# A change to a kernel

A Trainium2 kernel in raw Bass. Each change is traced through the code before it is run; then its result is given, and at the end why.

## The inputs

The reference program's inputs, by name, type and shape:

~~~text
L0_attn_x: float32 [16, 512, 256]
L0_attn_Wq: float32 [512, 256]
L0_attn_Wkv_down: float32 [64, 256]
L0_attn_Wk_up: float32 [512, 64]
L0_attn_Wv_up: float32 [512, 64]
L0_attn_Wo: float32 [256, 512]
L0_ffn_w_gate: float32 [704, 256]
L0_ffn_w_up: float32 [704, 256]
L0_ffn_w_down: float32 [256, 704]
~~~

## The kernel

This version passes the check below. Parts that the changes do not touch are left out, as marked.

~~~python
from contextlib import ExitStack
import concourse.bass as bass
from concourse import mybir
ALU = mybir.AluOpType
ACT = mybir.ActivationFunctionType
AX = mybir.AxisListType
F32 = mybir.dt.float32
F32R = mybir.dt.float32r
U32 = mybir.dt.uint32
P = 128
BLOCK = 16
EXPONENT = 0x7F800000
MAGIC = 1.5 * 2.0 ** 22
LEAST_SCALE = 1e-12
SHRINK = 1.0 + 2.0 ** -22
LN_EPS = 1e-5
SCALE_STEPS = 4
ROUND_STEPS = 3
class At:
    def __init__(self, c, k=0, i=None):
        self.c, self.k, self.i = c, k, i
    def plus(self, d):
        return At(self.c + d, self.k, self.i)
    def over(self, n):
        return At(self.c // n, self.k // n, self.i)
    def times(self, n, d=0):
        return At(self.c * n + d, self.k * n, self.i)
    def value(self):
        return self.c if self.i is None else self.i * self.k + self.c
    def n(self, per=1, add=0):
        return self.times(per, add).value()
    def any(self, per=1, add=0):
        return self.i is not None or self.c * per + add > 0
    def within(self, n):
        return self.i is not None or 0 <= self.c < n
def transformer_layer(nc, x, Wq, Wkv_down, Wk_up, Wv_up, Wo, w_gate, w_up, w_down, out):
    B, T, D = x.shape
    R = Wkv_down.shape[0]
    HD = Wq.shape[0]
    DH = 64
    H = HD // DH
    I = w_gate.shape[0]
    PAIRS = H // 2
    QH = 4
    CH = T // P
    KD = D // P
    HALF = I // 2
    IB = [(a, min(P, HALF - a)) for a in range(0, HALF, P)]
    NB = len(IB)
    SLOTS = B * H
    assert R == DH == 64 and H == 2 * CH and T == 512 and KD == 2 and HALF % BLOCK == 0 and NB == 3
    assert B % 2 == 0 and B >= 6
    with ExitStack() as ctx:
        def sb(name, shape, dt=F32):
            return ctx.enter_context(nc.sbuf_tensor(name, shape, dt))
        def sem(name):
            return ctx.enter_context(nc.semaphore(name))
# ... lines 58 to 62 left out
        xt_lo = sb("xt_lo", [P, 2, 2 * KD, T], F32R)
        lat = sb("lat", [P, 2, T], F32R)
        lat1 = sb("lat1", [R + 1, 2, T], F32R)
        lat_tok = sb("lat_tok", [P, 2, CH, P], F32R)
        lat_tok_lo = sb("lat_tok_lo", [P, 2, CH, R], F32R)
        q_hi = sb("q_hi", [P, QH, T], F32R)
        q_lo = sb("q_lo", [R + 1, QH, T], F32R)
        with nc.sbuf_tensor("weights_in", [P, 3 * CH * T], F32) as stage:
            pflat = stage[:, :]
        probs = sb("probs", [P, CH, T])
        probs_hi = sb("probs_hi", [P, CH, T], F32R)
        probs_lo = sb("probs_lo", [P, CH, T], F32R)
        raw = sb("raw", [P, 2, T])
        inv_b = sb("inv_b", [R, 2, T])
        on = sb("on", [P, T])
        on_hi = sb("on_hi", [P, PAIRS, T], F32R)
        on_lo = sb("on_lo", [P, PAIRS, T], F32R)
        hid = sb("hid", [P, 2, HALF])
        hq = sb("hq", [P, 2, NB * P])
        ht_hi = sb("ht_hi", [P, 2, NB, P], F32R)
        ht_lo = sb("ht_lo", [P, 2, NB, P], F32R)
        h_norm = sb("h_norm", [P, HALF])
        x_norm = sb("x_norm", [P, D])
        NBH, NBX = HALF // BLOCK, D // BLOCK
# ... lines 87 to 98 left out
        ident = sb("ident", [P, P])
        row_max = sb("row_max", [P, 2, CH])
        neg_max = sb("neg_max", [CH, 2, P], F32R)
        den = sb("den", [32, 2, T // 32])
        inv_den = sb("inv_den", [32, 2, T // 32])
        stats = sb("stats", [P, 2, 6])
        mean_var = sb("mean_var", [P, 2, 2])
        rstd = sb("rstd", [P, 2, 2])
        minus_half = sb("minus_half", [P, 1])
        inv_rows = nc.dram_tensor("inv_rows", (2, T), F32).ap()
        aflat = acc[:, :, :, :].rearrange("p a b c -> p (a b c)")
        NR = -(-I // P)
        gate_w = pflat[:, 0:NR * D].rearrange("p (n d) -> p n d", d=D)
# ... lines 112 to 116 left out
        wv_bd = pflat[:, o1:o1 + PAIRS * P].rearrange("p (n r) -> p n r", r=P)
        up_w = aflat[:, 0:NR * D].rearrange("p (n d) -> p n d", d=D)
        latw = aflat[:, NR * D:NR * D + D]
        wq_w = raw[:, :, :].rearrange("p a (b d) -> p (a b) d", d=D)
        wo_w = x_in[:, 1, :, :].rearrange("p (n a) d -> p n (a d)", n=KD)
        o1 += PAIRS * P
        wo_t = pflat[:, o1:o1 + PAIRS * D].rearrange("p (n d) -> p n d", d=D)
        def psum(name):
            return ctx.enter_context(nc.psum_tensor(name, [P, 512], F32))
        mx = [psum("mx0"), psum("mx1")]
        st = [psum("st0"), psum("st1")]
        po = psum("po")
        m0, m1, m2 = psum("m0"), psum("m1"), psum("m2")
# ... lines 130 to 132 left out
        ones_ready = sem("ones_ready")
# ... lines 134 to 158 left out
        ltok_part = sem("ltok_part")
        ltok_done = sem("ltok_done")
# ... lines 161 to 166 left out
        neg_done = sem("neg_done")
        neg_placed = [sem(f"neg_placed{b}") for b in range(2)]
        st_psum = sem("st_psum")
        exp_hi_done = sem("exp_hi_done")
        exp_done = sem("exp_done")
        p_lo_pool = sem("p_lo_pool")
        p_lo_dve = sem("p_lo_dve")
        pv_done = sem("pv_done")
        raw_done = sem("raw_done")
        den_moved = sem("den_moved")
        inv_done = sem("inv_done")
        inv_stored = sem("inv_stored")
        inv_spread = sem("inv_spread")
        on_done = sem("on_done")
        on_hi_done = sem("on_hi_done")
        on_lo_done = sem("on_lo_done")
        gate_psum = sem("gate_psum")
        up_psum = sem("up_psum")
# ... lines 185 to 191 left out
        hq_done = sem("hq_done")
# ... lines 193 to 197 left out
        wov_psum = sem("wov_psum")
        out_done = sem("out_done")
        out_stored = [[sem(f"out_stored{b}{j}") for j in range(2)] for b in range(2)]
        def next_chunk(t):
            n = t.plus(11).over(2)
            return n if t.c % 2 and n.within(B * CH) else None
        def norm_chunk(t):
            return next_chunk(t.plus(1))
        def q_pair(t):
            m = t.plus(3).over(2)
            return m if t.c % 2 and m.within(B * PAIRS) else None
        def lat_seq(t):
            s = t.over(H).plus(1)
            return s if t.c % H == 4 and s.within(B) else None
        def ltok_seq(t):
            s = t.over(H).plus(1)
            return s if t.c % H == 6 and s.within(B) else None
        def wov_half(t):
            s = t.over(H).plus(-1)
            m = s.times(2, t.c % H - 3)
            return m if t.c % H in (3, 4) and m.within(B * 2) else None
        LEAD = [At(c) for c in range(-12, 0)]
        TAIL = [At(SLOTS + c) for c in range(6)]
        def lead_slots(slot):
            for t in LEAD:
                slot(t)
        def all_slots(eng, slot):
            for c in range(2 * H):
                slot(At(c))
            with eng.Fori(1, B // 2 - 1) as i:
                for c in range(2 * H):
                    slot(At(c, 2 * H, i))
            for c in range(SLOTS - 2 * H, SLOTS):
                slot(At(c))
            for t in TAIL:
                slot(t)
        def early_jobs():
            yield ("lat", None, P, KD * P, wl_hi[:, :, :].rearrange("p k c -> p (k c)"),
                   wl_lo[:, :, :].rearrange("p k c -> p (k c)"), 1.0)
            for k in range(KD):
                yield ("qk", k, P, H * R, wqk_hi[:, k, :], wqk_lo[:, k, :], DH ** -0.5)
            for m in range(0, PAIRS, 2):
                yield ("wo_t", m, P, 2 * D, wo_t[:, m:m + 2, :].rearrange("p a d -> p (a d)"), None, 1.0)
            for m in range(0, PAIRS, 2):
                yield ("ov", m, P, 2 * D, wov_hi[:, m:m + 2, :].rearrange("p a d -> p (a d)"),
                       wov_lo[:, m:m + 2, :].rearrange("p a d -> p (a d)"), 1.0)
        def late_jobs():
            for w, off in ((gate_w, 0), (up_w, I)):
                for n in range(0, NR, 4):
                    for k in range(KD):
                        rows = min(4 * P, I - n * P)
                        a = off + n * P
                        yield ("gu", (w, k, n, rows), P, rows, wgu_hi[:, k, a:a + rows], wgu_lo[:, k, a:a + rows], 1.0)
            for j in range(2):
                for n, (a, w) in enumerate(IB):
                    yield ("down", (j * HALF + a, w), w, D, wd_hi[0:w, j, n, :], wd_lo[0:w, j, n, :], 0.5)
        spare = aflat[:, (NR + 1) * D:(NR + 1) * D + 8 * NBH].rearrange("p (r k b) -> p r k b", r=2, k=4)
        w_small = [h_small[:, 0, :, :], h_small[:, 1, :, :], spare[:, 0, :, :], spare[:, 1, :, :]]
        def w_set(n):
            return h_norm if n % 2 == 0 else on
        EARLY = list(early_jobs())
        JOBS = EARLY + list(late_jobs())
        WBANKS = [st[0], st[1], po, m0]
        LOWS = [sum(job[5] is not None for job in JOBS[:n]) for n in range(len(JOBS) + 1)]
        def lead_work(t):
            i = t.c + len(LEAD)
            quants = (min(2 * i, len(WQUANT)), min(2 * i + 2, len(WQUANT)))
            last = [0] * 7 + [len(EARLY)] + [len(EARLY) + 8] * 2 + [len(JOBS)] * 2
            return range(*quants), range(last[i - 1] if i else 0, last[i])
        WQUANT = []
# ... lines 268 to 273 left out
        def _(sp):
            def load_x(s, c):
                if s.i is None and s.c == 1 and c == 0:
                    sp.wait_ge(w_psum, len(EARLY))
                if s.i is None and s.c >= 2:
                    sp.wait_ge(down_taken, s.plus(-2).n(H, 2 * c + 1))
                sp.dma_start(x_in[:, s.c % 2, c, :], x[s.value(), c * P:(c + 1) * P, :]).then_inc(x_loaded[s.c % 2][c], 16)
# ... lines 281 to 295 left out
                                 src.rearrange("(n u p) r -> u p n r", u=2, p=DH)[u]).then_inc(w_loaded, 16)
            sp.dma_start(down_w, w_down.rearrange("(n p) i -> p n i", p=P)).then_inc(f_loaded[2], 16)
            def slot(t):
                u = t.plus(-2)
                if u.within(SLOTS):
                    sp.wait_ge(raw_done, u.n(1, 1))
                    sp.dma_start(den[:, u.c % 2, :], raw[R:R + 1, u.c % 2, :]).then_inc(den_moved, 16)
                u = t.plus(1)
                if u.within(SLOTS):
                    sp.wait_ge(neg_done, u.n(1, 1))
                    sp.dma_start(q_lo[R:R + 1, u.c % QH, :].bitcast(F32), neg_max[:, u.c % 2, :].bitcast(F32)).then_inc(neg_placed[u.c % 2], 16)
                u = t.plus(-2)
                if u.within(SLOTS):
                    sp.wait_ge(inv_done, u.n(1, 1))
                    sp.dma_start(inv_rows[u.c % 2].rearrange("(p j) -> p j", p=32), inv_den[:, u.c % 2, :]).then_inc(inv_stored, 16)
                m = wov_half(t.plus(-1))
                if m is not None:
                    s, j = m.over(2), m.c % 2
                    if t.i is None:
                        sp.wait_ge(out_done, m.n(1, 1))
                    sp.dma_start(out[s.value(), j * 2 * P:(j + 1) * 2 * P, :].rearrange("(c p) d -> p c d", p=P),
                                 acc[:, s.c % 2, 2 * j:2 * j + 2, :]).then_inc(out_stored[s.c % 2][j], 16)
                s = t.plus(-3).over(H).plus(2)
                if t.c % 2 and s.plus(-1).within(B - 1):
                    load_x(s, (t.c - 3) % H // 2)
                if u.within(SLOTS):
                    sp.wait_ge(inv_stored, u.n(16, 16))
                    sp.dma_start(inv_b[:, u.c % 2, :], inv_rows[u.c % 2:u.c % 2 + 1, :].broadcast_to([R, T])).then_inc(inv_spread, 16)
            lead_slots(slot)
            all_slots(sp, slot)
            for b in range(2):
# ... lines 327 to 329 left out
        def _(pool):
# ... lines 331 to 336 left out
            def blocks(ap):
                return ap.rearrange("p (b e) -> p b e", e=BLOCK)
            def times_blocks(dst, src, per_block):
                rows, cols = src.shape
                return pool.tensor_tensor(blocks(dst), blocks(src),
                                          per_block.unsqueeze(2).broadcast_to([rows, cols // BLOCK, BLOCK]), ALU.mult)
            def weight_norm(q):
                w, rows, cols = WQUANT[q]
                if q >= 2:
                    pool.wait_ge(wq_done, q - 1)
                pool.wait_ge(w_scales, SCALE_STEPS * (q + 1))
                times_blocks(w_set(q)[0:rows, 0:cols], w[0:rows, :], w_small[q % 4][0:rows, 3, 0:cols // BLOCK]).then_inc(w_norm_done, 1)
            def weights(t, half):
                for q in lead_work(t)[0][half:half + 1]:
                    w, rows, cols = WQUANT[q]
                    if q == 0:
                        weight_norm(0)
                    if q + 1 < len(WQUANT):
                        weight_norm(q + 1)
                    ratio = w_set(q)[0:rows, 0:cols]
                    pool.wait_ge(w_round, ROUND_STEPS * (q + 1))
                    pool.tensor_tensor(ratio, ratio, hid[0:rows, q % 2, 0:cols], ALU.subtract).then_inc(w_grid, 1)
                    pool.wait_ge(w_grid, q + 1)
                    times_blocks(w[0:rows, :], ratio, w_small[q % 4][0:rows, 1, 0:cols // BLOCK]).then_inc(wq_done, 1)
            def probs_low(t, kc):
                if t.within(SLOTS):
                    pool.wait_ge(exp_done, t.n(CH, kc + 1))
                    if t.any(CH, kc + 1 - CH):
                        pool.wait_ge(pv_done, t.n(CH, kc + 1 - CH))
                    pool.tensor_tensor(probs_lo[:, kc, :], probs[:, kc, :], probs_hi[:, kc, :].bitcast(F32),
                                       ALU.subtract).then_inc(p_lo_pool, 1)
            def slot(t):
                u = t.plus(-3)
                if u.within(SLOTS):
                    v, m = u.c % 2, u.over(2)
                    pool.wait_ge(inv_spread, u.n(16, 16))
                    if m.any():
                        pool.wait_ge(on_hi_done, m.n())
                    if m.any():
                        pool.wait_ge(on_lo_done, m.n())
                    if v and t.within(SLOTS):
                        pool.wait_ge(p_lo_pool, t.n(CH - 1))
                    elif v:
                        pool.wait_ge(p_lo_pool, SLOTS * (CH - 1))
                        if t.c > SLOTS:
                            pool.wait_ge(hq_done, SLOTS)
                            pool.wait_ge(on_done, u.n())
                    pool.tensor_tensor(on[v * R:(v + 1) * R, :], raw[0:R, v, :], inv_b[:, v, :], ALU.mult).then_inc(on_done, 1)
                    if v:
                        pool.wait_ge(on_done, u.n(1, 1))
                w = t.plus(-1)
                if w.within(SLOTS):
                    pool.wait_ge(h_round, w.n(ROUND_STEPS, ROUND_STEPS))
# ... lines 390 to 406 left out
                                       ALU.pow).then_inc(rstd_step, 1)
                if t.i is None and t.c < 0:
                    weights(t, 0)
                probs_low(t, 0)
                if t.within(SLOTS):
                    if t.any():
                        pool.wait_ge(hq_done, t.n())
                    pool.wait_ge(h_scales, t.n(SCALE_STEPS, SCALE_STEPS))
                    times_blocks(h_norm[:, :], hid[:, t.c % 2, :], h_small[:, t.c % 2, 3, :]).then_inc(h_norm_done, 1)
                probs_low(t, 1)
                if n is not None:
                    if n.any():
                        pool.wait_ge(xq_done, n.n())
                    pool.wait_ge(x_scales, n.n(SCALE_STEPS, SCALE_STEPS))
                    times_blocks(x_norm[:, :], xn[:, n.c % 2, :], x_small[:, n.c % 2, 3, :]).then_inc(x_norm_done, 1)
                if t.i is None and t.c < 0:
                    weights(t, 1)
                probs_low(t, 2)
                if u.within(SLOTS) and u.c % 2:
                    m = u.over(2)
                    pool.wait_ge(on_hi_done, m.n(1, 1))
                    if m.over(PAIRS).any(2):
                        pool.wait_ge(wov_psum, m.over(PAIRS).n(2))
                    pool.tensor_tensor(on_lo[:, m.c % PAIRS, :], on[:, :], on_hi[:, m.c % PAIRS, :].bitcast(F32),
                                       ALU.subtract).then_inc(on_lo_done, 1)
            lead_slots(slot)
            all_slots(pool, slot)
        @block.scalar
        def _(act):
            def jobs(numbers):
                for n in numbers:
                    _, _, rows, cols, hi, _, factor = JOBS[n]
                    act.wait_ge(w_psum, n + 1)
                    act.activation(hi, WBANKS[n % 4][0:rows, 0:cols], ACT.Copy, scale=factor).then_inc(w_hi_done, 1)
            def slot(t):
                def exp(kc):
                    if t.within(SLOTS):
                        act.wait_ge(st_psum, t.n(CH, kc + 1))
                        if t.any(CH, kc + 1 - CH):
                            act.wait_ge(pv_done, t.n(CH, kc + 1 - CH))
                        act.activation(probs_hi[:, kc, :], st[kc % 2][:, :], ACT.Exp).then_inc(exp_hi_done, 1)
                        if kc == CH - 1 and t.any():
                            act.wait_ge(p_lo_dve, t.n())
                        elif kc < CH - 1 and t.any(CH - 1, kc + 2 - CH):
                            act.wait_ge(p_lo_pool, t.n(CH - 1, kc + 2 - CH))
                        act.activation(probs[:, kc, :], st[kc % 2][:, :], ACT.Exp).then_inc(exp_done, 1)
                if t.within(SLOTS):
                    act.wait_ge(gate_psum, t.n(1, 1))
                    if t.any(1, -1):
# ... lines 456 to 467 left out
                                   ACT.Copy).then_inc(ht_hi_done, 1)
                exp(0)
                exp(1)
                u = t.plus(-1)
                if u.within(SLOTS):
                    act.wait_ge(pv_done, u.n(CH, CH))
                    if u.any(1, -1):
                        act.wait_ge(on_done, u.n(1, -1))
                    act.activation(raw[:, u.c % 2, :], po[:, :], ACT.Copy).then_inc(raw_done, 1)
                exp(2)
                exp(3)
                s = lat_seq(t)
# ... lines 480 to 495 left out
                    act.wait_ge(xt_psum, n.n(1, 1))
                    act.activation(xt_hi[:, b, :, c * P:(c + 1) * P], m2[:, :].rearrange("p (k q) -> p k q", k=2 * KD),
                                   ACT.Copy).then_inc(xt_hi_done, 1)
                s = ltok_seq(t)
                if s is not None:
                    act.wait_ge(ltok_psum, s.n(1, 1))
                    act.activation(lat_tok[:, s.c % 2, :, 0:R], m2[:, :].rearrange("p (c r) -> p c r", c=CH)[:, :, 0:R],
                                   ACT.Copy).then_inc(ltok_part, 1)
                u = t.plus(-3)
                if u.within(SLOTS) and u.c % 2:
                    m = u.over(2)
                    act.wait_ge(on_done, u.n(1, 1))
                    if m.over(PAIRS).any(2):
                        act.wait_ge(wov_psum, m.over(PAIRS).n(2))
                    act.activation(on_hi[:, m.c % PAIRS, :], on[:, :], ACT.Copy).then_inc(on_hi_done, 1)
            for t in LEAD:
                jobs(lead_work(t)[1])
                slot(t)
            all_slots(act, slot)
        @block.vector
        def _(dve):
            def scales(src, small, step, done):
                rows, cols = src.shape
                b = src.rearrange("p (b e) -> p b e", e=BLOCK)
                least = 2 * LEAST_SCALE if step is h_scales else LEAST_SCALE
                dve.tensor_reduce(small[:, 0, :], b, AX.X, ALU.max, apply_absolute_value=True).then_inc(step, 1)
                dve.wait_ge(step, done.n(SCALE_STEPS, 1))
                dve.tensor_scalar(small[:, 2, :], small[:, 0, :], SHRINK / 6.0, SHRINK * least, ALU.mult, ALU.max).then_inc(step, 1)
                dve.tensor_scalar(small[:, 1, :], small[:, 0, :], 1.0 / 6.0, least, ALU.mult, ALU.max).then_inc(step, 1)
                dve.wait_ge(step, done.n(SCALE_STEPS, 2))
                dve.reciprocal(small[:, 3, :], small[:, 2, :]).then_inc(step, 1)
            def to_grid(a, e, step, done):
                dve.tensor_scalar(e.bitcast(U32), a.bitcast(U32), EXPONENT, None, ALU.bitwise_and).then_inc(step, 1)
                dve.wait_ge(step, done.n(ROUND_STEPS, 1))
                dve.tensor_scalar(e, e, 1.0, MAGIC, ALU.max, ALU.mult).then_inc(step, 1)
                dve.wait_ge(step, done.n(ROUND_STEPS, 2))
                dve.tensor_tensor(a, a, e, ALU.add).then_inc(step, 1)
            def jobs(numbers):
                for n in numbers:
                    _, _, rows, cols, hi, lo, factor = JOBS[n]
                    if lo is not None:
                        dve.wait_ge(w_hi_done, n + 1)
                        dve.scalar_tensor_tensor(lo, WBANKS[n % 4][0:rows, 0:cols], factor, hi.bitcast(F32),
                                                 ALU.mult, ALU.subtract).then_inc(w_lo_done, 1)
            def max_rows(t, qc):
                u = t.plus(2)
                if u.within(SLOTS):
                    dve.wait_ge(mx_psum, u.n(CH, qc + 1))
                    dve.tensor_reduce(row_max[:, u.c % 2, qc:qc + 1], mx[qc % 2][:, :], AX.X, ALU.max).then_inc(mx_taken, 1)
            def weight_scales(q):
                w, rows, cols = WQUANT[q]
                if q in (0, NR, 2 * NR):
                    dve.wait_ge(f_loaded[q // NR], 16 * (2 if q < 2 * NR else 1))
                if q >= 4:
                    dve.wait_ge(wq_done, q - 3)
                scales(w[0:rows, :], w_small[q % 4][0:rows, :, 0:cols // BLOCK], w_scales, At(q))
            def weights(t, half):
                for q in lead_work(t)[0][half:half + 1]:
                    w, rows, cols = WQUANT[q]
                    for a in range(q + 2 if q else 0, min(q + 3, len(WQUANT))):
                        weight_scales(a)
                    dve.wait_ge(w_norm_done, q + 1)
                    if q >= 2:
                        dve.wait_ge(w_grid, q - 1)
                    to_grid(w_set(q)[0:rows, 0:cols], hid[0:rows, q % 2, 0:cols], w_round, At(q))
            def slot(t):
# ... lines 562 to 586 left out
                    dve.wait_ge(up_psum, t.n(1, 1))
                    dve.wait_ge(silu_done, t.n(1, 1))
                    dve.tensor_tensor(h, h, m1[:, 0:HALF], ALU.mult).then_inc(hid_done, 1)
                if u.within(SLOTS):
                    dve.wait_ge(den_moved, u.n(16, 16))
                    if u.any(16, -16):
                        dve.wait_ge(inv_stored, u.n(16, -16))
                    dve.reciprocal(inv_den[:, u.c % 2, :], den[:, u.c % 2, :]).then_inc(inv_done, 1)
                if t.within(SLOTS):
                    dve.wait_ge(hid_done, t.n(1, 1))
                    if t.any(1, -1):
                        dve.wait_ge(hq_done, t.n(1, -1))
                    scales(h, h_small[:, t.c % 2, :, :], h_scales, t)
                max_rows(t, 2)
                max_rows(t, 3)
                if u.within(SLOTS):
                    s, c, j = u.over(H), u.c % H // 2, u.c % 2
# ... lines 604 to 650 left out
                    dve.wait_ge(xt_hi_done, m.n(1, 1))
                    dve.tensor_tensor(xt_lo[:, v, :, c * P:(c + 1) * P], m2[:, :].rearrange("p (k q) -> p k q", k=2 * KD),
                                      xt_hi[:, v, :, c * P:(c + 1) * P].bitcast(F32), ALU.subtract).then_inc(xt_lo_done, 1)
                s = ltok_seq(t)
                if s is not None:
                    dve.wait_ge(ltok_part, s.n(1, 1))
                    dve.tensor_copy(lat_tok_lo[:, s.c % 2, :, :],
                                    m2[:, :].rearrange("p (c r) -> p c r", c=CH)[:, :, R:P]).then_inc(ltok_done, 1)
                if t.within(SLOTS):
                    kc = CH - 1
                    dve.wait_ge(exp_done, t.n(CH, CH))
                    dve.tensor_tensor(probs_lo[:, kc, :], probs[:, kc, :], probs_hi[:, kc, :].bitcast(F32),
                                      ALU.subtract).then_inc(p_lo_dve, 1)
                if n is not None:
                    dve.wait_ge(x_norm_done, n.n(1, 1))
                    to_grid(x_norm[:, :], xq[:, n.c % 2, :], x_round, n)
            dve.memset(lat1[R:R + 1, :, :].bitcast(F32), 1.0).then_inc(ones_ready, 1)
            dve.memset(hq[:, :, HALF:NB * P], 0.0).then_inc(ones_ready, 1)
            dve.memset(lat_tok[:, :, :, R:P].bitcast(F32), 1.0).then_inc(ones_ready, 1)
            dve.memset(wd_hi[:, :, NB - 1, :].bitcast(F32), 0.0).then_inc(ones_ready, 1)
            dve.memset(wd_lo[:, :, NB - 1, :].bitcast(F32), 0.0).then_inc(ones_ready, 1)
            for t in LEAD:
# ... lines 673 to 677 left out
        def _(pe):
            def limbs(dst, terms):
                ms = [m for lh, ll, rh, rl in terms for m in ((lh, rh), (lh, rl), (ll, rh))]
                for n, (a, b) in enumerate(ms):
                    last = pe.matmul(dst, a, b, start=(n == 0), stop=(n == len(ms) - 1))
                return last
            QUANTS = {}
# ... lines 685 to 690 left out
            def jobs(numbers):
                for n in numbers:
                    kind, index = JOBS[n][:2]
                    bank = WBANKS[n % 4]
                    if n == 0:
                        pe.wait_ge(const_ready, 3)
                        pe.wait_ge(w_loaded, 16 * 8)
                    if n in QUANTS:
                        pe.wait_ge(wq_done, QUANTS[n])
                    if n >= 4:
                        pe.wait_ge(w_hi_done, n - 3)
                        pe.wait_ge(w_lo_done, LOWS[n - 3])
                    if kind == "gu":
                        w, k, a, rows = index
                        for r in range(0, rows, P):
                            m = min(P, rows - r)
                            last = pe.transpose(bank[:, r:r + m], w[0:m, a + r // P, k * P:(k + 1) * P], ident[0:m, 0:m])
                    elif kind == "down":
                        a, w = index
                        for k in range(KD):
                            last = pe.transpose(bank[0:w, k * P:(k + 1) * P], down_w[:, k, a:a + w], ident[:, :])
                    elif kind == "lat":
                        for k in range(KD):
                            last = pe.transpose(bank[:, k * P:(k + 1) * P], latw[:, k * P:(k + 1) * P], ident[:, :])
                    elif kind == "qk":
                        for m in range(PAIRS):
                            last = pe.matmul(bank[:, m * P:(m + 1) * P], wq_w[:, m, index * P:(index + 1) * P],
                                             wk_bd[:, m, :], start=True, stop=True)
                    elif kind == "wo_t":
                        for m in range(2):
                            for k in range(KD):
                                last = pe.transpose(bank[:, m * D + k * P:m * D + (k + 1) * P],
                                                    wo_w[:, k, (index + m) * P:(index + m + 1) * P], ident[:, :])
                    else:
                        pe.wait_ge(w_hi_done, n - 1)
                        for m in range(2):
                            last = pe.matmul(bank[:, m * D:(m + 1) * D], wv_bd[:, index + m, :], wo_t[:, index + m, :],
                                             start=True, stop=True)
                    last.then_inc(w_psum, 1)
            def m1_free(t):
                if q_pair(t) is not None:
                    pe.wait_ge(q_hi_done, q_pair(t).n(4, 4))
                    pe.wait_ge(q_lo_done, q_pair(t).n(2, 2))
                elif lat_seq(t) is not None:
                    pe.wait_ge(lat_hi_done, lat_seq(t).n(2, 2))
                    pe.wait_ge(lat_lo_done, lat_seq(t).n(1, 1))
                elif t.within(SLOTS):
                    pe.wait_ge(hid_done, t.n(1, 1))
            def m2_free(t):
                if next_chunk(t) is not None:
                    pe.wait_ge(xt_hi_done, next_chunk(t).n(1, 1))
                    pe.wait_ge(xt_lo_done, next_chunk(t).n(1, 1))
                elif ltok_seq(t) is not None:
                    pe.wait_ge(ltok_part, ltok_seq(t).n(1, 1))
                    pe.wait_ge(ltok_done, ltok_seq(t).n(1, 1))
                elif t.plus(-2).within(SLOTS):
                    pe.wait_ge(ht_hi_done, t.n(1, -1))
                    pe.wait_ge(ht_lo_done, t.n(1, -1))
                elif t.plus(1).within(SLOTS):
                    pe.wait_ge(neg_done, t.n(1, 2))
# ... lines 751 to 762 left out
            def turn_hidden(t):
                u = t.plus(-2)
                if u.within(SLOTS):
                    if t.plus(1).within(SLOTS):
                        pe.wait_ge(neg_done, t.n(1, 2))
                    else:
                        m2_free(t.plus(-1))
                    pe.wait_ge(hq_done, u.n(1, 1))
                    for k in range(NB):
                        last = pe.transpose(m2[:, k * P:(k + 1) * P], hq[:, u.c % 2, k * P:(k + 1) * P], ident[:, :])
                    last.then_inc(ht_psum, 1)
            def key_scores(t, kc):
                if t.within(SLOTS):
                    s, h = t.over(H), t.c % QH
                    if kc == 0:
                        pe.wait_ge(q_lo_done, t.n(1, 1))
                        pe.wait_ge(neg_placed[t.c % 2], t.over(2).n(16, 16))
                    if t.any(CH, kc - 1):
                        pe.wait_ge(exp_done, t.n(CH, kc - 1))
                    keys = slice(kc * P, (kc + 1) * P)
                    pe.matmul(st[kc % 2][:, :], lat[:, s.c % 2, keys], q_hi[:, h, :], start=True, stop=False)
                    pe.matmul(st[kc % 2][:, :], lat1[:, s.c % 2, keys], q_lo[:, h, :], start=False, stop=True).then_inc(st_psum, 1)
            def weigh(t, n):
                u, kc = (t.plus(-1), n + 2) if n < 2 else (t, n - 2)
                if u.within(SLOTS):
                    s = u.over(H)
                    if kc == 0:
                        if u.any():
                            pe.wait_ge(raw_done, u.n())
                        pe.wait_ge(ltok_done, s.n(1, 1))
                    pe.wait_ge(exp_done, u.n(CH, kc + 1))
                    pe.matmul(po[:, :], lat_tok[:, s.c % 2, kc, :], probs_hi[:, kc, :], start=(kc == 0), stop=False)
                    pe.matmul(po[0:R, :], lat_tok_lo[:, s.c % 2, kc, :], probs_hi[:, kc, :], start=False, stop=False)
                    if kc < CH - 1:
                        pe.wait_ge(p_lo_pool, u.n(CH - 1, kc + 1))
                    else:
                        pe.wait_ge(p_lo_dve, u.n(1, 1))
                    pe.matmul(po[:, :], lat_tok[:, s.c % 2, kc, :], probs_lo[:, kc, :],
                              start=False, stop=(kc == CH - 1)).then_inc(pv_done, 1)
            def slot(t):
                if t.within(SLOTS):
                    s, c, j = t.over(H), t.c % H // 2, t.c % 2
# ... lines 805 to 876 left out
                                                                for p in range(PAIRS)])
                    last.then_inc(wov_psum, 1)
                n = next_chunk(t)
                s = ltok_seq(t)
                if n is not None or s is not None:
                    if t.plus(-2).within(SLOTS):
                        pe.wait_ge(ht_hi_done, t.n(1, -1))
                        pe.wait_ge(ht_lo_done, t.n(1, -1))
# ... lines 885 to 894 left out
                            last = pe.transpose(m2[:, (v * KD + k) * P:(v * KD + k + 1) * P],
                                                src[:, n.c % 2, k * P:(k + 1) * P], ident[:, :])
                    last.then_inc(xt_psum, 1)
                if s is not None:
                    pe.wait_ge(lat_lo_done, s.n(1, 1))
                    for c in range(CH):
                        last = pe.transpose(m2[:, c * P:(c + 1) * P], lat[:, s.c % 2, c * P:(c + 1) * P].bitcast(F32), ident[:, :])
                    last.then_inc(ltok_psum, 1)
# ... lines 903 to 912 left out
_INS = ['L0_attn_x', 'L0_attn_Wq', 'L0_attn_Wkv_down', 'L0_attn_Wk_up', 'L0_attn_Wv_up', 'L0_attn_Wo',
        'L0_ffn_w_gate', 'L0_ffn_w_up', 'L0_ffn_w_down']
def kernel(**inputs):
# ... lines 916 to 921 left out
    for name in _INS:
        a = _np.ascontiguousarray(inputs[name])
        arrays[f"in_{name}_dram"] = a
        args.append(nc.dram_tensor(f"in_{name}_dram", a.shape, _mybir.dt.from_np(a.dtype), kind="ExternalInput").ap())
    shape = inputs['L0_attn_x'].shape
    out = nc.dram_tensor("out_dram", shape, _mybir.dt.float32, kind="ExternalOutput").ap()
# ... lines 928 to 930 left out
~~~

## The check

Each version is built for the chip and then run in the instruction-level simulator with its race detector on. The run must end, and the outputs must be finite and agree with the reference within bounds. A version can fail by a data race, a semaphore race, a deadlock, NaN or inf, wrong values, a read of memory that it has not written, or a refusal by the build. The simulator fills memory that was never written with NaN and refuses most reads of bytes that still belong to an earlier tile.

## Change 1, to the kernel above

~~~diff
--- before.py
+++ after.py
@@ -63,19 +63,15 @@
         xt_lo = sb("xt_lo", [P, 2, 2 * KD, T], F32R)
         lat = sb("lat", [P, 2, T], F32R)
         lat1 = sb("lat1", [R + 1, 2, T], F32R)
-        lat_tok = sb("lat_tok", [P, 2, CH, P], F32R)
-        lat_tok_lo = sb("lat_tok_lo", [P, 2, CH, R], F32R)
+        lat_tok = sb("lat_tok", [P, 2, CH, R + 2])
         q_hi = sb("q_hi", [P, QH, T], F32R)
         q_lo = sb("q_lo", [R + 1, QH, T], F32R)
         with nc.sbuf_tensor("weights_in", [P, 3 * CH * T], F32) as stage:
             pflat = stage[:, :]
-        probs = sb("probs", [P, CH, T])
-        probs_hi = sb("probs_hi", [P, CH, T], F32R)
-        probs_lo = sb("probs_lo", [P, CH, T], F32R)
-        raw = sb("raw", [P, 2, T])
-        inv_b = sb("inv_b", [R, 2, T])
-        on = sb("on", [P, T])
+        probs = sb("probs", [P, 2, CH, T])
         on_hi = sb("on_hi", [P, PAIRS, T], F32R)
+        wq_in = sb("wq_in", [P, CH, D])
+        on = sb("on", [P, 2, CH, P])
         on_lo = sb("on_lo", [P, PAIRS, T], F32R)
         hid = sb("hid", [P, 2, HALF])
         hq = sb("hq", [P, 2, NB * P])
@@ -99,13 +95,11 @@
         ident = sb("ident", [P, P])
         row_max = sb("row_max", [P, 2, CH])
         neg_max = sb("neg_max", [CH, 2, P], F32R)
-        den = sb("den", [32, 2, T // 32])
-        inv_den = sb("inv_den", [32, 2, T // 32])
+        inv_den = sb("inv_den", [P, 2, CH])
         stats = sb("stats", [P, 2, 6])
         mean_var = sb("mean_var", [P, 2, 2])
         rstd = sb("rstd", [P, 2, 2])
         minus_half = sb("minus_half", [P, 1])
-        inv_rows = nc.dram_tensor("inv_rows", (2, T), F32).ap()
         aflat = acc[:, :, :, :].rearrange("p a b c -> p (a b c)")
         NR = -(-I // P)
         gate_w = pflat[:, 0:NR * D].rearrange("p (n d) -> p n d", d=D)
@@ -117,7 +111,7 @@
         wv_bd = pflat[:, o1:o1 + PAIRS * P].rearrange("p (n r) -> p n r", r=P)
         up_w = aflat[:, 0:NR * D].rearrange("p (n d) -> p n d", d=D)
         latw = aflat[:, NR * D:NR * D + D]
-        wq_w = raw[:, :, :].rearrange("p a (b d) -> p (a b) d", d=D)
+        wq_w = wq_in[:, :, :]
         wo_w = x_in[:, 1, :, :].rearrange("p (n a) d -> p n (a d)", n=KD)
         o1 += PAIRS * P
         wo_t = pflat[:, o1:o1 + PAIRS * D].rearrange("p (n d) -> p n d", d=D)
@@ -167,17 +161,11 @@
         neg_done = sem("neg_done")
         neg_placed = [sem(f"neg_placed{b}") for b in range(2)]
         st_psum = sem("st_psum")
-        exp_hi_done = sem("exp_hi_done")
         exp_done = sem("exp_done")
-        p_lo_pool = sem("p_lo_pool")
-        p_lo_dve = sem("p_lo_dve")
         pv_done = sem("pv_done")
-        raw_done = sem("raw_done")
-        den_moved = sem("den_moved")
         inv_done = sem("inv_done")
-        inv_stored = sem("inv_stored")
-        inv_spread = sem("inv_spread")
         on_done = sem("on_done")
+        on_psum = sem("on_psum")
         on_hi_done = sem("on_hi_done")
         on_lo_done = sem("on_lo_done")
         gate_psum = sem("gate_psum")
@@ -212,6 +200,9 @@
         def ltok_seq(t):
             s = t.over(H).plus(1)
             return s if t.c % H == 6 and s.within(B) else None
+        def turned_pair(t):
+            m = t.plus(-2).over(2)
+            return m if t.c % 2 == 0 and m.within(B * PAIRS) else None
         def wov_half(t):
             s = t.over(H).plus(-1)
             m = s.times(2, t.c % H - 3)
@@ -254,7 +245,7 @@
         spare = aflat[:, (NR + 1) * D:(NR + 1) * D + 8 * NBH].rearrange("p (r k b) -> p r k b", r=2, k=4)
         w_small = [h_small[:, 0, :, :], h_small[:, 1, :, :], spare[:, 0, :, :], spare[:, 1, :, :]]
         def w_set(n):
-            return h_norm if n % 2 == 0 else on
+            return h_norm if n % 2 == 0 else on[:, 0, :, :].rearrange("p c r -> p (c r)")
         EARLY = list(early_jobs())
         JOBS = EARLY + list(late_jobs())
         WBANKS = [st[0], st[1], po, m0]
@@ -296,18 +287,10 @@
                                  src.rearrange("(n u p) r -> u p n r", u=2, p=DH)[u]).then_inc(w_loaded, 16)
             sp.dma_start(down_w, w_down.rearrange("(n p) i -> p n i", p=P)).then_inc(f_loaded[2], 16)
             def slot(t):
-                u = t.plus(-2)
-                if u.within(SLOTS):
-                    sp.wait_ge(raw_done, u.n(1, 1))
-                    sp.dma_start(den[:, u.c % 2, :], raw[R:R + 1, u.c % 2, :]).then_inc(den_moved, 16)
                 u = t.plus(1)
                 if u.within(SLOTS):
                     sp.wait_ge(neg_done, u.n(1, 1))
                     sp.dma_start(q_lo[R:R + 1, u.c % QH, :].bitcast(F32), neg_max[:, u.c % 2, :].bitcast(F32)).then_inc(neg_placed[u.c % 2], 16)
-                u = t.plus(-2)
-                if u.within(SLOTS):
-                    sp.wait_ge(inv_done, u.n(1, 1))
-                    sp.dma_start(inv_rows[u.c % 2].rearrange("(p j) -> p j", p=32), inv_den[:, u.c % 2, :]).then_inc(inv_stored, 16)
                 m = wov_half(t.plus(-1))
                 if m is not None:
                     s, j = m.over(2), m.c % 2
@@ -318,9 +301,6 @@
                 s = t.plus(-3).over(H).plus(2)
                 if t.c % 2 and s.plus(-1).within(B - 1):
                     load_x(s, (t.c - 3) % H // 2)
-                if u.within(SLOTS):
-                    sp.wait_ge(inv_stored, u.n(16, 16))
-                    sp.dma_start(inv_b[:, u.c % 2, :], inv_rows[u.c % 2:u.c % 2 + 1, :].broadcast_to([R, T])).then_inc(inv_spread, 16)
             lead_slots(slot)
             all_slots(sp, slot)
             for b in range(2):
@@ -358,32 +338,7 @@
                     pool.tensor_tensor(ratio, ratio, hid[0:rows, q % 2, 0:cols], ALU.subtract).then_inc(w_grid, 1)
                     pool.wait_ge(w_grid, q + 1)
                     times_blocks(w[0:rows, :], ratio, w_small[q % 4][0:rows, 1, 0:cols // BLOCK]).then_inc(wq_done, 1)
-            def probs_low(t, kc):
-                if t.within(SLOTS):
-                    pool.wait_ge(exp_done, t.n(CH, kc + 1))
-                    if t.any(CH, kc + 1 - CH):
-                        pool.wait_ge(pv_done, t.n(CH, kc + 1 - CH))
-                    pool.tensor_tensor(probs_lo[:, kc, :], probs[:, kc, :], probs_hi[:, kc, :].bitcast(F32),
-                                       ALU.subtract).then_inc(p_lo_pool, 1)
             def slot(t):
-                u = t.plus(-3)
-                if u.within(SLOTS):
-                    v, m = u.c % 2, u.over(2)
-                    pool.wait_ge(inv_spread, u.n(16, 16))
-                    if m.any():
-                        pool.wait_ge(on_hi_done, m.n())
-                    if m.any():
-                        pool.wait_ge(on_lo_done, m.n())
-                    if v and t.within(SLOTS):
-                        pool.wait_ge(p_lo_pool, t.n(CH - 1))
-                    elif v:
-                        pool.wait_ge(p_lo_pool, SLOTS * (CH - 1))
-                        if t.c > SLOTS:
-                            pool.wait_ge(hq_done, SLOTS)
-                            pool.wait_ge(on_done, u.n())
-                    pool.tensor_tensor(on[v * R:(v + 1) * R, :], raw[0:R, v, :], inv_b[:, v, :], ALU.mult).then_inc(on_done, 1)
-                    if v:
-                        pool.wait_ge(on_done, u.n(1, 1))
                 w = t.plus(-1)
                 if w.within(SLOTS):
                     pool.wait_ge(h_round, w.n(ROUND_STEPS, ROUND_STEPS))
@@ -407,13 +362,11 @@
                                        ALU.pow).then_inc(rstd_step, 1)
                 if t.i is None and t.c < 0:
                     weights(t, 0)
-                probs_low(t, 0)
                 if t.within(SLOTS):
                     if t.any():
                         pool.wait_ge(hq_done, t.n())
                     pool.wait_ge(h_scales, t.n(SCALE_STEPS, SCALE_STEPS))
                     times_blocks(h_norm[:, :], hid[:, t.c % 2, :], h_small[:, t.c % 2, 3, :]).then_inc(h_norm_done, 1)
-                probs_low(t, 1)
                 if n is not None:
                     if n.any():
                         pool.wait_ge(xq_done, n.n())
@@ -421,14 +374,6 @@
                     times_blocks(x_norm[:, :], xn[:, n.c % 2, :], x_small[:, n.c % 2, 3, :]).then_inc(x_norm_done, 1)
                 if t.i is None and t.c < 0:
                     weights(t, 1)
-                probs_low(t, 2)
-                if u.within(SLOTS) and u.c % 2:
-                    m = u.over(2)
-                    pool.wait_ge(on_hi_done, m.n(1, 1))
-                    if m.over(PAIRS).any(2):
-                        pool.wait_ge(wov_psum, m.over(PAIRS).n(2))
-                    pool.tensor_tensor(on_lo[:, m.c % PAIRS, :], on[:, :], on_hi[:, m.c % PAIRS, :].bitcast(F32),
-                                       ALU.subtract).then_inc(on_lo_done, 1)
             lead_slots(slot)
             all_slots(pool, slot)
         @block.scalar
@@ -442,14 +387,9 @@
                 def exp(kc):
                     if t.within(SLOTS):
                         act.wait_ge(st_psum, t.n(CH, kc + 1))
-                        if t.any(CH, kc + 1 - CH):
-                            act.wait_ge(pv_done, t.n(CH, kc + 1 - CH))
-                        act.activation(probs_hi[:, kc, :], st[kc % 2][:, :], ACT.Exp).then_inc(exp_hi_done, 1)
-                        if kc == CH - 1 and t.any():
-                            act.wait_ge(p_lo_dve, t.n())
-                        elif kc < CH - 1 and t.any(CH - 1, kc + 2 - CH):
-                            act.wait_ge(p_lo_pool, t.n(CH - 1, kc + 2 - CH))
-                        act.activation(probs[:, kc, :], st[kc % 2][:, :], ACT.Exp).then_inc(exp_done, 1)
+                        if t.any(CH, kc + 1 - 2 * CH):
+                            act.wait_ge(pv_done, t.n(CH, kc + 1 - 2 * CH))
+                        act.activation(probs[:, t.c % 2, kc, :], st[kc % 2][:, :], ACT.Exp).then_inc(exp_done, 1)
                 if t.within(SLOTS):
                     act.wait_ge(gate_psum, t.n(1, 1))
                     if t.any(1, -1):
@@ -468,12 +408,6 @@
                                    ACT.Copy).then_inc(ht_hi_done, 1)
                 exp(0)
                 exp(1)
-                u = t.plus(-1)
-                if u.within(SLOTS):
-                    act.wait_ge(pv_done, u.n(CH, CH))
-                    if u.any(1, -1):
-                        act.wait_ge(on_done, u.n(1, -1))
-                    act.activation(raw[:, u.c % 2, :], po[:, :], ACT.Copy).then_inc(raw_done, 1)
                 exp(2)
                 exp(3)
                 s = lat_seq(t)
@@ -496,18 +430,17 @@
                     act.wait_ge(xt_psum, n.n(1, 1))
                     act.activation(xt_hi[:, b, :, c * P:(c + 1) * P], m2[:, :].rearrange("p (k q) -> p k q", k=2 * KD),
                                    ACT.Copy).then_inc(xt_hi_done, 1)
+                m = turned_pair(t)
+                if m is not None:
+                    act.wait_ge(on_psum, m.n(1, 1))
+                    if m.over(PAIRS).any(2):
+                        act.wait_ge(wov_psum, m.over(PAIRS).n(2))
+                    act.activation(on_hi[:, m.c % PAIRS, :], m2[:, :], ACT.Copy).then_inc(on_hi_done, 1)
                 s = ltok_seq(t)
                 if s is not None:
                     act.wait_ge(ltok_psum, s.n(1, 1))
                     act.activation(lat_tok[:, s.c % 2, :, 0:R], m2[:, :].rearrange("p (c r) -> p c r", c=CH)[:, :, 0:R],
                                    ACT.Copy).then_inc(ltok_part, 1)
-                u = t.plus(-3)
-                if u.within(SLOTS) and u.c % 2:
-                    m = u.over(2)
-                    act.wait_ge(on_done, u.n(1, 1))
-                    if m.over(PAIRS).any(2):
-                        act.wait_ge(wov_psum, m.over(PAIRS).n(2))
-                    act.activation(on_hi[:, m.c % PAIRS, :], on[:, :], ACT.Copy).then_inc(on_hi_done, 1)
             for t in LEAD:
                 jobs(lead_work(t)[1])
                 slot(t)
@@ -587,16 +520,22 @@
                     dve.wait_ge(up_psum, t.n(1, 1))
                     dve.wait_ge(silu_done, t.n(1, 1))
                     dve.tensor_tensor(h, h, m1[:, 0:HALF], ALU.mult).then_inc(hid_done, 1)
-                if u.within(SLOTS):
-                    dve.wait_ge(den_moved, u.n(16, 16))
-                    if u.any(16, -16):
-                        dve.wait_ge(inv_stored, u.n(16, -16))
-                    dve.reciprocal(inv_den[:, u.c % 2, :], den[:, u.c % 2, :]).then_inc(inv_done, 1)
                 if t.within(SLOTS):
                     dve.wait_ge(hid_done, t.n(1, 1))
                     if t.any(1, -1):
                         dve.wait_ge(hq_done, t.n(1, -1))
                     scales(h, h_small[:, t.c % 2, :, :], h_scales, t)
+                v = t.plus(-1)
+                if v.within(SLOTS):
+                    m, inv = v.over(2), inv_den[:, v.c % 2, :]
+                    heads = po[:, :].rearrange("p (c r) -> p c r", c=CH)
+                    dve.wait_ge(pv_done, v.n(CH, CH))
+                    dve.reciprocal(inv, heads[:, :, R]).then_inc(inv_done, 1)
+                    dve.wait_ge(inv_done, v.n(1, 1))
+                    if m.any(1, -1):
+                        dve.wait_ge(on_psum, m.n(1, -1))
+                    dve.tensor_tensor(on[:, m.c % 2, :, v.c % 2 * R:(v.c % 2 + 1) * R], heads[:, :, 0:R],
+                                      inv.unsqueeze(2).broadcast_to([P, CH, R]), ALU.mult).then_inc(on_done, 1)
                 max_rows(t, 2)
                 max_rows(t, 3)
                 if u.within(SLOTS):
@@ -651,22 +590,23 @@
                     dve.wait_ge(xt_hi_done, m.n(1, 1))
                     dve.tensor_tensor(xt_lo[:, v, :, c * P:(c + 1) * P], m2[:, :].rearrange("p (k q) -> p k q", k=2 * KD),
                                       xt_hi[:, v, :, c * P:(c + 1) * P].bitcast(F32), ALU.subtract).then_inc(xt_lo_done, 1)
+                m = turned_pair(t)
+                if m is not None:
+                    dve.wait_ge(on_hi_done, m.n(1, 1))
+                    dve.tensor_tensor(on_lo[:, m.c % PAIRS, :], m2[:, :], on_hi[:, m.c % PAIRS, :].bitcast(F32),
+                                      ALU.subtract).then_inc(on_lo_done, 1)
                 s = ltok_seq(t)
                 if s is not None:
+                    whole = lat_tok[:, s.c % 2, :, 0:R]
                     dve.wait_ge(ltok_part, s.n(1, 1))
-                    dve.tensor_copy(lat_tok_lo[:, s.c % 2, :, :],
-                                    m2[:, :].rearrange("p (c r) -> p c r", c=CH)[:, :, R:P]).then_inc(ltok_done, 1)
-                if t.within(SLOTS):
-                    kc = CH - 1
-                    dve.wait_ge(exp_done, t.n(CH, CH))
-                    dve.tensor_tensor(probs_lo[:, kc, :], probs[:, kc, :], probs_hi[:, kc, :].bitcast(F32),
-                                      ALU.subtract).then_inc(p_lo_dve, 1)
+                    dve.tensor_tensor(whole, m2[:, :].rearrange("p (c r) -> p c r", c=CH)[:, :, R:P], whole,
+                                      ALU.add).then_inc(ltok_done, 1)
                 if n is not None:
                     dve.wait_ge(x_norm_done, n.n(1, 1))
                     to_grid(x_norm[:, :], xq[:, n.c % 2, :], x_round, n)
             dve.memset(lat1[R:R + 1, :, :].bitcast(F32), 1.0).then_inc(ones_ready, 1)
             dve.memset(hq[:, :, HALF:NB * P], 0.0).then_inc(ones_ready, 1)
-            dve.memset(lat_tok[:, :, :, R:P].bitcast(F32), 1.0).then_inc(ones_ready, 1)
+            dve.memset(lat_tok[:, :, :, R:R + 2], 1.0).then_inc(ones_ready, 1)
             dve.memset(wd_hi[:, :, NB - 1, :].bitcast(F32), 0.0).then_inc(ones_ready, 1)
             dve.memset(wd_lo[:, :, NB - 1, :].bitcast(F32), 0.0).then_inc(ones_ready, 1)
             for t in LEAD:
@@ -741,8 +681,9 @@
                     pe.wait_ge(xt_hi_done, next_chunk(t).n(1, 1))
                     pe.wait_ge(xt_lo_done, next_chunk(t).n(1, 1))
                 elif ltok_seq(t) is not None:
-                    pe.wait_ge(ltok_part, ltok_seq(t).n(1, 1))
                     pe.wait_ge(ltok_done, ltok_seq(t).n(1, 1))
+                elif turned_pair(t) is not None:
+                    pe.wait_ge(on_lo_done, turned_pair(t).n(1, 1))
                 elif t.plus(-2).within(SLOTS):
                     pe.wait_ge(ht_hi_done, t.n(1, -1))
                     pe.wait_ge(ht_lo_done, t.n(1, -1))
@@ -788,17 +729,14 @@
                     s = u.over(H)
                     if kc == 0:
                         if u.any():
-                            pe.wait_ge(raw_done, u.n())
+                            pe.wait_ge(on_done, u.n())
                         pe.wait_ge(ltok_done, s.n(1, 1))
                     pe.wait_ge(exp_done, u.n(CH, kc + 1))
-                    pe.matmul(po[:, :], lat_tok[:, s.c % 2, kc, :], probs_hi[:, kc, :], start=(kc == 0), stop=False)
-                    pe.matmul(po[0:R, :], lat_tok_lo[:, s.c % 2, kc, :], probs_hi[:, kc, :], start=False, stop=False)
-                    if kc < CH - 1:
-                        pe.wait_ge(p_lo_pool, u.n(CH - 1, kc + 1))
-                    else:
-                        pe.wait_ge(p_lo_dve, u.n(1, 1))
-                    pe.matmul(po[:, :], lat_tok[:, s.c % 2, kc, :], probs_lo[:, kc, :],
-                              start=False, stop=(kc == CH - 1)).then_inc(pv_done, 1)
+                    for qc in range(CH):
+                        last = pe.matmul(po[:, qc * P:qc * P + R + 1], probs[:, u.c % 2, kc, qc * P:(qc + 1) * P],
+                                         lat_tok[:, s.c % 2, kc, 0:R + 1], start=(kc == 0 and qc == 0),
+                                         stop=(kc == CH - 1), skip_group_check=True)
+                    last.then_inc(pv_done, 1)
             def slot(t):
                 if t.within(SLOTS):
                     s, c, j = t.over(H), t.c % H // 2, t.c % 2
@@ -877,8 +815,9 @@
                                                                 for p in range(PAIRS)])
                     last.then_inc(wov_psum, 1)
                 n = next_chunk(t)
+                m = turned_pair(t)
                 s = ltok_seq(t)
-                if n is not None or s is not None:
+                if n is not None or m is not None or s is not None:
                     if t.plus(-2).within(SLOTS):
                         pe.wait_ge(ht_hi_done, t.n(1, -1))
                         pe.wait_ge(ht_lo_done, t.n(1, -1))
@@ -895,7 +834,14 @@
                             last = pe.transpose(m2[:, (v * KD + k) * P:(v * KD + k + 1) * P],
                                                 src[:, n.c % 2, k * P:(k + 1) * P], ident[:, :])
                     last.then_inc(xt_psum, 1)
+                if m is not None:
+                    pe.wait_ge(on_done, m.n(2, 2))
+                    for c in range(CH):
+                        last = pe.transpose(m2[:, c * P:(c + 1) * P], on[:, m.c % 2, c, :], ident[:, :])
+                    last.then_inc(on_psum, 1)
                 if s is not None:
+                    if m is not None:
+                        pe.wait_ge(on_lo_done, m.n(1, 1))
                     pe.wait_ge(lat_lo_done, s.n(1, 1))
                     for c in range(CH):
                         last = pe.transpose(m2[:, c * P:(c + 1) * P], lat[:, s.c % 2, c * P:(c + 1) * P].bitcast(F32), ident[:, :])
~~~

### Trace

1. The hunks in order.
   - `lat_tok` becomes fp32 `[P, 2, CH, R + 2]`. `lat_tok_lo`, `probs_hi`, `probs_lo`, `raw` and `inv_b` go. `probs` gains a parity index. `on_hi` moves up behind it, `wq_in` is new, and `on` becomes `[P, 2, CH, P]`.
   - `inv_den` becomes `[P, 2, CH]`; `den` and the DRAM `inv_rows` go. `wq_w` now views `wq_in`.
   - Seven semaphores go and `on_psum` is added. `turned_pair` gives pair (t-2)/2 on even t. `w_set` views `on[:, 0]`.
   - SP loses its three denominator DMAs with their waits on `raw_done`, `inv_done` and `inv_stored`.
   - Pool loses `probs_low`, the write of `on` and the write of `on_lo`, with their waits.
   - ACT runs one Exp per block, loses the `raw` copy, and writes `on_hi` from `m2` at `turned_pair`.
   - DVE takes the reciprocal from `po`, writes `on`, writes `on_lo` from `m2`, and sums `lat_tok`. Its memset is narrowed to columns R and R+1.
   - PE gets a new branch in `m2_free`, a new `weigh`, transposes of `on` into `m2`, and a wait before the `ltok` transposes.

2. Constants: CH = 4, H = 8, PAIRS = 4, KD = 2, D = 256. Does the `weights_in` alias still fit? The stage is 3*4*512*4 = 24576 bytes. `probs` is 2*4*512*4 = 16384 bytes and `on_hi` is 4*512*4 = 8192, together 24576. If the allocator places them as before, the same range is overlaid. The first Exp follows ACT's lead jobs, which wait for `w_psum`, so PE has finished the weights. `wq_in` gives `wq_w` its own 4096 bytes. Its loading line is left out, but it would go through the name `wq_w`. No net growth shows in these hunks, since three larger buffers disappear.

3. Is the new `weigh` legal, and does it accumulate correctly? The stationary operand is `probs[:, u.c % 2, kc, qc * P:(qc + 1) * P]`, [128,128] fp32. The moving operand is [128,65] fp32. The output is columns qc*128 to qc*128+64 of `po`, inside one 2 KiB bank. Only kc = 0, qc = 0 has `start`. The Trainium skill's PSUM page says that such a matmul clears the whole bank's bits on the quadrants written, after which a matmul without the flag overwrites where bits are clear. The qc column ranges are disjoint and each covers 128 partitions, so all four sums form correctly.

4. Reads of `po`. DVE waits `pv_done` for `v.n(CH, CH)`. For v = 0 that is 4, all four kc groups. It reads columns 0 to R, which are all written. The reciprocal's result is guarded by `dve.wait_ge(inv_done, v.n(1, 1))`. PE's next start waits `on_done` for `u.n()`, so slot 1 needs 1. The bank passes between the engines cleanly. Each DVE instruction has one PSUM tensor input, which is legal.

5. Reuse of `probs`. Slot t writes parity t % 2 after `pv_done` reaches 4t+kc-7. For t = 2, kc = 0 that is 1, PE's use of slot 0's block 0. This closes. Reuse of `on`: pair m = 2 overwrites parity 0 after `on_psum` reaches 1, which is pair 0's transposes done. This closes too.

6. `lat_tok`: ACT writes the high half, then DVE waits `ltok_part` and adds the low half from `m2`. PE waits `ltok_done`. Columns R and R+1 come from the memset, counted in `ones_ready` as before; the line that waits on it is left out.

7. Sharing of `m2`. At even t PE transposes `on` after the `ht_hi_done` and `ht_lo_done` waits (t = 2 needs 1 each). At t % 8 == 6 the `ltok` transposes follow `pe.wait_ge(on_lo_done, m.n(1, 1))`. In the next slot, `m2_free` for the previous t waits `on_lo_done`, or `ltok_done` where the `ltok` transposes came last. In the tail, t = SLOTS carries the last pair, and `turn_hidden` at SLOTS+1 calls `m2_free` for it. No collision of accesses appears, but PE now depends on ACT's copy before its next use of `m2`.

8. Does ACT's copy always become possible? `act.wait_ge(wov_psum, m.over(PAIRS).n(2))` protects the four `on_hi` places.
   - m = 0 to 3: `m.over(PAIRS)` is 0, so there is no wait. These run at t = 2, 4, 6 and 8.
   - m = 4: t = 2*4+2 = 10. `m.over(PAIRS)` is 1, so the wait is `wov_psum` >= 2.

9. When does `wov_psum` reach 2? By `wov_half`, t = 11 gives s = 0 and half 0, and t = 12 gives half 1. PE's calling line is left out, but SP stores at `wov_half(t.plus(-1))`, and the six tail slots fit production at SLOTS+3 and SLOTS+4. The printed `last.then_inc(wov_psum, 1)` counts one per half, so the value 2 belongs to slot 12.

10. Could the omitted call run earlier than that helper suggests? In the old code pair 3 finished its `on_hi` at the end of ACT's slot 10 (u = t-3 = 7). Both halves must read it, so under the passing schedule the second half could not belong to slot 9 or earlier. With halves in consecutive slots, placing the second in slot 10 would put the first in slot 9, where PE would have been waiting for ACT's slot 10. The old placement of pair 4 was t = 12, matching the second half. The change advances pair 4 by two slots and leaves `wov_half` alone.

11. Can PE reach slot 12 while ACT waits in slot 10? ACT issues in order, so its slot-11 Exps stand behind the wait.
   - In PE's slot 11, `key_scores` for kc = 2 waits `exp_done` >= 4*11+1 = 45. ACT has produced at most 44.
   - The `m2` route blocks as well: `m2_free` for t = 10 waits `on_lo_done` >= 5. DVE's pair-4 write waits `on_hi_done` >= 5, which the blocked ACT instruction would provide.

   PE therefore cannot finish slot 11 or issue the second half in slot 12. ACT waits on PE and PE waits on ACT. No other engine increments `wov_psum` in any printed line.

12. Removed SP waits: in the loop, `load_x` and the output store have no explicit wait of their own and formerly followed `raw_done` and `inv_done`. The remaining `neg_done` wait may still cover them, but its producer is left out. The loop begins at slot 16, after the blocked slot 10, so this cannot be met first. DVE's missing direct `wov_psum` wait for `on_lo` is closed through `on_hi_done`.

13. Weighing: arithmetic, bank use and buffer parity all close. The certain fault is the cycle at pair 4, in straight-line slot 10, independent of timing. The possible SP race lies later. The forecast is a deadlock; the small remaining doubt is PE's omitted call of the output projection.

Verdict before the run: it deadlocks (chance of passing: 7 in 100).

### Result

The version deadlocked.

~~~text
DeadlockException: Deadlock detected!
simulate(): machine quiescent with 14 timeline(s) still parked — deadlock:
  Core 0: PE waits for DVE, DVE waits for ACT, ACT waits for PE.
  The program has branches, so an instruction said to be still to come may never run.
  Core 0: PE is stuck at I-7218 (EventSemaphore, just before kernel.py:757): on_lo_done (Sem156) is 4 and must be >= 5. DVE I-3761 (TensorTensor, kernel.py:596) would add 1, but DVE is stuck at it; 19 more instructions would add to it.
  Core 0: DVE is stuck at I-3761 (TensorTensor, kernel.py:596): on_hi_done (
~~~

## Trying a fix

Steps 8 to 11 found this cycle: PE's `on_lo_done` is 4 where 5 is needed, and DVE's stuck `TensorTensor` lacks `on_hi_done`; the message is cut there. Pair 4 must turn no earlier than slot 12. Delaying `turned_pair` restores that order and keeps the projection schedule.

~~~diff
--- before.py
+++ after.py
@@ -202,5 +202,5 @@
             return s if t.c % H == 6 and s.within(B) else None
         def turned_pair(t):
-            m = t.plus(-2).over(2)
+            m = t.plus(-4).over(2)
             return m if t.c % 2 == 0 and m.within(B * PAIRS) else None
         def wov_half(t):
@@ -836,4 +836,6 @@
                     last.then_inc(xt_psum, 1)
                 if m is not None:
+                    if not t.plus(-2).within(SLOTS):
+                        m2_free(t.plus(-1))
                     pe.wait_ge(on_done, m.n(2, 2))
                     for c in range(CH):
~~~

Pair 3 turns in slot 10 and pair 4 in slot 12, where PE issues the projection before the transposes. The two `on` parities still suffice: pair m's first write follows pair m-2's transposes in slot 2m. The last pair moves to SLOTS+2, so `m2_free` of SLOTS+1 now guards `m2` against the last hidden transposes. The remaining risk is a hidden ordering fault after the removed SP waits, or one in left-out lines. Chance of passing: 77 in 100.

The patched version passed the check.

The run confirms that two slots' delay of `turned_pair` cures the fault; it was not run on a chip. "Must turn no earlier than slot 12" holds only while `wov_half` stays; moving that earlier is another place to try. The patch gives up the earlier turn. No run tested the tail `m2_free` alone. PE's call in slot 12 rested on left-out lines.

## Why change 1 failed

The wait `act.wait_ge(wov_psum, m.over(PAIRS).n(2))` guards each reuse of an `on_hi` place, the first being pair 4's. The printed message says that ACT waits for PE but is cut before ACT's own entry; that ACT stands at this wait is read from the code. It must stand where PE can issue both halves of the previous projection without anything that ACT does later.

In the passing kernel the slot offset protected it: the copy ran at u = t-3, so its first reuse fell in the slot of the second half.

The rule comes from the code. A chip would hang likewise (not run); the Trainium skill's debugging page lists unsatisfiable semaphore waits as a cause of hangs.

The trace in hindsight. The forecast of a deadlock was right. Steps 8 to 11 decided it, and their counts hold when recounted.

Step 2 is false in "three larger buffers disappear": five SBUF buffers of at least 2048 bytes per partition go (`lat_tok_lo`, `probs_hi`, `probs_lo`, `raw`, `inv_b`).

Steps 9 and 10 inferred PE's left-out call from `wov_half`; the deadlock and the pass of the patched version agree with that. Step 12's doubt about removed SP waits is not shown as a fault: the patched version keeps the same SP lines.

To carry over. When a pipelined kernel's consumer stage is moved to an earlier slot, recompute in which slot each semaphore value it waits for is produced, at the first reuse of the ring, and check that the producer's own waits do not lead back to the moved stage.
